# A change to a kernel

A Trainium2 kernel in raw Bass. Each change is traced through the code before it is run; then its result is given, and at the end why.

## The inputs

From the reference program:

~~~python
kernel_name = 'mk_adaln_d1_jaxref_r4_ba4b26'
_drawn_inputs = setup_inputs
def setup_inputs(seed: int=0):
    np.random.seed(seed)
    _w = jnp.asarray
    def _L0_attn_setup():
        import jax, jax.numpy as jnp
        import numpy as np
        NUM_HEADS = 16
        key = jax.random.key(seed)
        k1, k2, k3, k4 = jax.random.split(key, 4)
        B, N, D = (4, 512, 256)
        inputs = jax.random.normal(k1, (B, N, D), dtype=jnp.float32)
        w_in = jax.random.normal(k2, (3 * D, D), dtype=jnp.float32) * D ** (-0.5)
        w_out = jax.random.normal(k3, (D, D), dtype=jnp.float32) * D ** (-0.5)
        b_out = jax.random.normal(k4, (D,), dtype=jnp.float32) * 0.02
        return {'inputs': inputs, 'w_in': w_in, 'w_out': w_out, 'b_out': b_out}
    _L0_attn_in = _L0_attn_setup()
    def _L0_ffn_setup():
        import jax, jax.numpy as jnp
        import numpy as np
        DIM = 256
        def _reference_tuple_inner(x, W_r, W_k, W_v, mu_r, mu_k):
            B, T, C = x.shape
            x_prev = jnp.concatenate([jnp.zeros((B, 1, C), x.dtype), x[:, :-1, :]], axis=1)
            xr = mu_r * x + (1.0 - mu_r) * x_prev
            xk = mu_k * x + (1.0 - mu_k) * x_prev
            r = jax.nn.sigmoid(jnp.einsum('btc,dc->btd', xr, W_r))
            k = jnp.einsum('btc,dc->btd', xk, W_k)
            k_act = jnp.square(jax.nn.relu(k))
            out = r * jnp.einsum('btc,dc->btd', k_act, W_v)
            new_state = x[:, -1, :]
            return (out, new_state)
        key = jax.random.key(seed)
        ks = jax.random.split(key, 6)
        B, T, C = (8, 512, DIM)
        x = jax.random.normal(ks[0], (B, T, C), dtype=jnp.float32)
        s = 1.0 / np.sqrt(C)
        W_r = jax.random.uniform(ks[1], (C, C), jnp.float32, -s, s)
        W_k = jax.random.uniform(ks[2], (C, C), jnp.float32, -s, s)
        W_v = jax.random.uniform(ks[3], (C, C), jnp.float32, -s, s)
        mu_r = jax.random.uniform(ks[4], (C,), jnp.float32)
        mu_k = jax.random.uniform(ks[5], (C,), jnp.float32)
        return {'x': x, 'W_r': W_r, 'W_k': W_k, 'W_v': W_v, 'mu_r': mu_r, 'mu_k': mu_k}
    _L0_ffn_in = _L0_ffn_setup()
    _L0_c = _w((lambda *s: np.random.randn(*s).astype(np.float32) * 0.05)(8, 256))
    _L0_wmod = _w((lambda *s: np.random.randn(*s).astype(np.float32) * 0.05)(256, 6 * 256) * 256 ** (-0.5))
    _d = {'L0_attn_inputs': _L0_attn_in['inputs'], 'L0_attn_w_in': _L0_attn_in['w_in'], 'L0_attn_w_out': _L0_attn_in['w_out'], 'L0_attn_b_out': _L0_attn_in['b_out'], 'L0_ffn_W_r': _L0_ffn_in['W_r'], 'L0_ffn_W_k': _L0_ffn_in['W_k'], 'L0_ffn_W_v': _L0_ffn_in['W_v'], 'L0_ffn_mu_r': _L0_ffn_in['mu_r'], 'L0_ffn_mu_k': _L0_ffn_in['mu_k'], 'L0_c': _L0_c, 'L0_wmod': _L0_wmod}
    _x0 = _d['L0_attn_inputs']
    _d['L0_attn_inputs'] = jax.random.normal(jax.random.fold_in(jax.random.key(seed), 1), (8, 1024, 256), dtype=_x0.dtype)
    del _x0
    return _d
def setup_inputs(seed=0):
    import zlib
    import numpy as np
    out = dict(_drawn_inputs(seed))
    spreads = {}
    factors = {'L0_attn_b_out': 25.454,
     'L0_ffn_W_r': 8.0,
     'L0_ffn_W_k': 3.02,
     'L0_ffn_W_v': 2.769,
     'L0_ffn_mu_r': 8.0,
     'L0_ffn_mu_k': 5.006}
    for name, (base, spread) in spreads.items():
        noise = np.random.default_rng([zlib.crc32(name.encode()), seed]).standard_normal(out[name].shape)
        drawn = base * np.exp(spread * noise) if base else spread * noise
        out[name] = jnp.asarray(drawn.astype(out[name].dtype))
    for name, factor in factors.items():
        out[name] = (out[name] * factor).astype(out[name].dtype)
    return out
~~~

## The kernel

This version passes the check below. Parts that the changes do not touch are left out, as marked.

~~~python
from contextlib import ExitStack
import concourse.bass as bass
from concourse import mybir
F32 = mybir.dt.float32
F32R = mybir.dt.float32r
BF16 = mybir.dt.bfloat16
I32 = mybir.dt.int32
ALU = mybir.AluOpType
ACT = mybir.ActivationFunctionType
AX_X = mybir.AxisListType.X
P = 128
B, N, D, H = 8, 1024, 256, 16
HD = D // H
KC = D // P
NT = N // P
G = 4
HALF = 512
QT = 256
STEPS = 12
COL_BANKS, ROW_BANKS = 2, 4
# ... lines 21 to 23 left out
Q_PARTS = (0, 0, 1)
K_PARTS = (0, 1, 0)
ROWS = len(Q_PARTS) * HD
MROWS = 2
ROW_TILE = 64
# ... lines 29 to 34 stand in the diff
    return ((0, 2), (1, 3)) if width <= QT else ((0,), (1,), (2,), (3,))
COL_HEADS = [bank_heads(q1 - q0) for q0, q1, _ in COL_STEPS]
COL_FIRST = [sum(len(n) for n in COL_HEADS[:t]) for t in range(STEPS + 1)]
COLS = COL_FIRST[STEPS]
def row_units():
    units = []
    for i in range(NT):
        spans = [(0, P * (i + 1))] if i < 4 else [(0, HALF), (HALF, P * (i + 1))]
        for second, (k0, k1) in enumerate(spans):
            units += [(i, heads, k0, k1, second) for heads in bank_heads(k1 - k0)]
    return units
# ... lines 46 to 48 left out
ORDER = ROW_UNITS[:MT0] + ["mt0"] + ROW_UNITS[MT0:]
MT1 = len(ORDER)
UNITS = MT1 + 1
PER_STEP = [4, 4, 4, 4, 5, 2, 4, 4, 2, 4, 2, 2]
assert sum(PER_STEP) == len(ORDER)
V_EARLY, V_STEPS, QK_STEPS, T_STEPS = (7, 9), (0, 3), (4, 5, 7, 8), (3, 5, 7, 9)
BACK_UNITS = ("out", "norm", "recept", "key", "value")
BACK_STEPS = dict(zip(BACK_UNITS, (2, 6, 10, 11, 13)))
BACK_END = 16
TAIL_START = (8, 11, 15, 18)
TAIL_TICKS = TAIL_START[-1] + BACK_END - STEPS
W_QK, W_V, W_R, W_K, W_F, W_O = 0, 1024, 1536, 2048, 2560, 3072
W_FIXED, W_ALL = 3072, 3584
def build(nc, x, w_in_t, w_out_t, b_out, w_r_t, w_k_t, w_v_t, mu_r, mu_k, c_t, wmod, out):
    x_tiles = x.rearrange("b (t p) c -> b p t c", p=P)
    out_tiles = out.rearrange("b (t p) c -> b p t c", p=P)
    def wait(eng, sem, value):
        if not (isinstance(value, int) and value <= 0):
            eng.wait_ge(sem, value)
    with ExitStack() as ctx:
        def sb(name, shape, dt=F32):
            return ctx.enter_context(nc.sbuf_tensor(name, shape, dt))
        def ps(name, shape, dt=F32):
            return ctx.enter_context(nc.psum_tensor(name, shape, dt))
        def sem(name):
            return ctx.enter_context(nc.semaphore(name))
        passed = {name: sem(f"passed_{name}") for name in ("sp", "pool", "dve")}
        def wait_apart(eng, name, semaphore, value):
            if not (isinstance(value, int) and value <= 0):
                eng.wait_ge(semaphore, value)
                eng.sem_inc(passed[name], 1)
# ... lines 80 to 82 left out
        dense_ps = ps("dense_ps", [P, 2, QT])
        dense_flat = dense_ps[:].rearrange("p a n -> p (a n)")
# ... lines 85 to 90 left out
        neg_half = sb("neg_half", [P, NT])
        mod_t = sb("mod_t", [P, B * 8])
        w_out = sb("w_out", [P, KC, D])
        gates_att = sb("gates_att", [P, 2, D])
        gates_mix = sb("gates_mix", [P, D])
        q_stack = [sb(f"q_stack{i}", [P, 2, G // 2, HALF], F32R) for i in range(2)]
        k_stack = [sb(f"k_stack{i}", [P, 2, G // 2, HALF], F32R) for i in range(2)]
        q_parts = [sb(f"q_part{i}", [P, N], F32R) for i in range(2)]
# ... lines 99 to 106 stand in the diff
        att = sb("att", [P, KC, N])
        sums = [sb(f"sums{i}", [P, G * HALF // 32]) for i in range(2)]
        recips = sb("recips", [P, KC, HALF])
        att_n = sb("att_n", [P, KC, N])
        o_hi = sb("o_hi", [P, KC, QT], F32R)
        o_lo = sb("o_lo", [P, KC, QT], F32R)
        xa = sb("xa", [P, NT, D])
# ... lines 114 to 119 left out
        h_full = sb("h_full", [P, KC, QT])
# ... lines 121 to 128 left out
        rstd_c = sb("rstd_c", [P, 2])
        shift_c = sb("shift_c", [P, 2])
        xn_c = sb("xn_c", [P, 2, D])
# ... lines 132 to 140 left out
        gate_rows = nc.dram_tensor("gate_rows", (B, 3 * D), F32, kind="Internal").ap()
        recip_rows = [nc.dram_tensor(f"recip_rows{i}", (H, HALF), F32, kind="Internal").ap() for i in range(2)]
        w_qk_loaded = sem("w_qk_loaded")
        w_loaded = sem("w_loaded")
# ... lines 145 to 151 stand in the diff
        consts_zero = sem("consts_zero")
        consts_done = sem("consts_done")
        w_hi_done = sem("w_hi_done")
        setup_chain = sem("setup_chain")
# ... lines 156 to 165 left out
        max_chain = sem("max_chain")
        max_split = sem("max_split")
# ... lines 168 to 181 left out
        var_a_done = sem("var_a_done")
        rstd_a_done = sem("rstd_a_done")
        shift_a_done = sem("shift_a_done")
        xn_a_done = sem("xn_a_done")
# ... lines 186 to 191 stand in the diff
        gates_mix_in = sem("gates_mix_in")
        out_stored_tail = sem("out_stored_tail")
        xq_in = [sem(f"xq_in{i}") for i in range(2)]
        xb_done = sem("xb_done")
# ... lines 196 to 204 left out
        shift_c_done = sem("shift_c_done")
        xn_c_done = sem("xn_c_done")
# ... lines 207 to 223 left out
        stats_first = first_small[:, 0:6 * NT].rearrange("p (t i) -> p t i", t=NT)
        mv_first = first_small[:, 64:64 + 2 * NT].rearrange("p (t i) -> p t i", t=NT)
        var_first = first_small[:, 96:96 + NT]
        rstd_first = first_small[:, 128:128 + NT]
        xn_first = att[:].rearrange("p c n -> p (c n)").rearrange("p (t d) -> p t d", t=NT)
# ... lines 229 to 231 left out
        gate_val = xn_c[0:B, :, :].rearrange("p a n -> p (a n)")
# ... lines 233 to 236 left out
        def attends(kind):
            return kind in ("start", "second", "mid", "last")
        def fronts(kind):
            return kind in ("first", "start", "second", "mid")
        def backs(kind):
            return kind in ("second", "mid", "last", "drain")
# ... lines 243 to 256 left out
        def timeline(b, kind):
            if kind == "drain":
                for t in range(TAIL_TICKS):
                    at = [(b - 1, G - 1, t + STEPS)] + [(b, s, t + STEPS - TAIL_START[s]) for s in range(G)]
                    yield 0, t, [(bb, s, u) for bb, s, u in at if 0 <= u < BACK_END]
                return
            for s in range(G):
                for t in range(STEPS):
                    at = []
# ... lines 266 to 285 left out
        def quarters(b, s):
            return b * G + (s - G)
# ... lines 288 to 312 left out
        def dense_units(b, kind):
            units = []
# ... lines 315 to 323 left out
        BEFORE = {"start": "first", "second": "start", "mid": "second", "last": "mid", "drain": "last"}
        def row_groups(t):
            first = sum(PER_STEP[:t])
            units = list(range(first, first + PER_STEP[t]))
            return units[:2], units[2:]
        def residual(bb, s):
            return xa[:, 2 * s:2 * s + 2, :] if bb == B else xq[s % 2][:]
# ... lines 331 to 338 left out
        def _(sp):
# ... lines 340 to 360 left out
            def fill_stacks(b, s, half, sides):
# ... lines 362 to 365 left out
                for side in sides:
                    stack, parts, which = ((q_stack, q_parts, Q_PARTS), (k_stack, k_parts, K_PARTS))[side]
                    for r, part in enumerate(which):
                        for odd in range(2):
                            at, lo = ROW_TILE * odd + HD * r, 64 * (s % 2) + 32 * odd
# ... lines 371 to 373 left out
            def place_max(stack, half):
                for part in range(MROWS):
                    for odd in range(2):
                        row, lo = ROW_TILE * odd + MAX_AT + part, 8 * (2 * part + odd)
                        sp.dma_start(stack[row:row + 1, half].rearrange("p g n -> p (g n)").bitcast(F32),
                                     max_rows[half][lo:lo + 8, :].bitcast(F32)).then_inc(max_placed[half], 16)
# ... lines 380 to 400 left out
            def store_tail(s):
                sp.wait_ge(out_done, quarters(B, s) + 1)
                sp.dma_start(out_tiles[B - 1:B, :, 2 * s:2 * s + 2, :], residual(B, s)).then_inc(out_stored_tail, 16)
# ... lines 404 to 411 left out
            def body(b, kind):
                for s in range(1 if kind == "drain" else G):
# ... lines 414 to 437 left out
                    if attends(kind):
# ... lines 439 to 444 left out
                    if fronts(kind) if s >= 2 else attends(kind):
                        fill_stacks(b, s + 2, 0, (0,) if kind == "first" and s == 2 else (0, 1))
                    if attends(kind) and s == G - 1:
# ... lines 448 to 455 left out
        def _(pool):
# ... lines 457 to 474 left out
            def open_first():
                pool.wait_ge(mv_a_done, 4)
                nc.gpsimd.tensor_scalar(var_first, mv_first[:, :, 1], EPS, None, ALU.add).then_inc(var_a_done, 4)
                pool.wait_ge(var_a_done, 4)
                nc.gpsimd.tensor_tensor(rstd_first, var_first, neg_half[:], ALU.pow).then_inc(rstd_a_done, 4)
                pool.wait_ge(rstd_a_done, 4)
# ... lines 481 to 487 stand in the diff
                nc.gpsimd.memset(v_ones[:], 1.0).then_inc(ones_done, 1)
                pool.wait_ge(ones_done, 1)
            def rstd(var, mv, out_t, shift, mv_done, var_done, rstd_done, shift_done, xn_done, count):
                wait_apart(pool, "pool", mv_done, count)
                wait(pool, xn_done, count - 1)
                nc.gpsimd.tensor_scalar(shift[:], mv[:, :, 0], -1.0, None, ALU.mult)
                nc.gpsimd.tensor_scalar(var[:], mv[:, :, 1], EPS, None, ALU.add).then_inc(var_done, 1)
                pool.wait_ge(var_done, count)
                nc.gpsimd.tensor_tensor(out_t[:], var[:], neg_half[:, 0:2], ALU.pow).then_inc(rstd_done, 1)
                pool.wait_ge(rstd_done, count)
                nc.gpsimd.tensor_tensor(shift[:], shift[:], out_t[:], ALU.mult).then_inc(shift_done, 1)
            def select(b, s, t):
                wait_apart(pool, "pool", exp_done, exp_index(b, s, COL_FIRST[t + 1]))
# ... lines 501 to 503 left out
            def front(b, kind, s, t):
                if s == 1 and fronts(kind) and attends(kind) and t + 1 in T_STEPS:
                    k = T_STEPS.index(t + 1)
                    rstd(var_a, mv_a, rstd_a, shift_a, mv_a_done, var_a_done, rstd_a_done, shift_a_done, xn_a_done,
                         b * 4 + (4 + k + 1))
                unit = front_unit(b, kind, s, t - 2)
                if unit and unit[0] == "transposed":
                    _, k, count = unit
                    cols = slice(QT * k, QT * (k + 1))
                    pool.wait_ge(free["transposed"], count)
                    nc.gpsimd.tensor_tensor(h_lo[:, :, cols], h_full[:], h_hi[:, :, cols].bitcast(F32),
                                            ALU.subtract).then_inc(h_lo_done, 1)
            def gate_out_weights(b):
                pool.wait_ge(gates_att_in, (b + 1) * 16)
                pool.wait_ge(ready["transposed"], b * 4 + (8 if b < B - 1 else 4))
                wait(pool, w_out_done, b)
                g = gates_att[:, 0:1, :].broadcast_to([P, KC, D])
                nc.gpsimd.tensor_tensor(gated[:], w_out[:], g, ALU.mult).then_inc(w_gated, 1)
                pool.wait_ge(w_gated, b + 1)
                wait(pool, ready["out"], b * G)
                hi, lo = (w[:, W_O:W_ALL].rearrange("p (k n) -> p k n", k=KC) for w in (w_hi, w_lo))
                nc.gpsimd.tensor_copy(hi, gated[:]).then_inc(w_out_hi_done, 1)
                pool.wait_ge(w_out_hi_done, b + 1)
                nc.gpsimd.tensor_tensor(lo, gated[:], hi.bitcast(F32), ALU.subtract).then_inc(w_out_done, 1)
            def back(b, s, u):
                q = quarters(b, s)
                tail = b == B
                xr = residual(b, s)
                if u == 2 and not tail:
                    pool.wait_ge(o_hi_done, q + 1)
                    nc.gpsimd.tensor_tensor(o_lo[:], att_n[:, :, QT * s:QT * (s + 1)], o_hi[:].bitcast(F32),
                                            ALU.subtract).then_inc(o_lo_done, 1)
                if u == (0 if tail else 2):
# ... lines 537 to 539 left out
                    nc.gpsimd.tensor_tensor(xr, xr, gb, ALU.add).then_inc(xb_done, 1)
# ... lines 541 to 543 left out
                if u == 8:
# ... lines 545 to 551 left out
                    pool.wait_ge(free["norm"], q + 1)
                    nc.gpsimd.tensor_tensor(h2_diff[:], now[:, :, 1:1 + QT], now[:, :, 0:QT],
                                            ALU.subtract).then_inc(diff_done, 1)
                if u == 10:
                    wait(pool, ready["key"], q)
                    for m in range(2):
                        pool.wait_ge(mix_hi_done, q * 2 + (m + 1))
                        nc.gpsimd.tensor_tensor(mix_lo[:, m], mixed[:, m], mix_hi[:, m].bitcast(F32),
                                                ALU.subtract).then_inc(mix_lo_done, 1)
                if u == 13 and not tail:
                    pool.wait_ge(k_hi_done, q + 1)
                    nc.gpsimd.tensor_tensor(k_lo[:], k_sq[:], k_hi[:].bitcast(F32), ALU.subtract
                                            ).then_inc(k_lo_done, 1)
                if u == 15:
                    if s == 0:
                        pool.wait_ge(gates_mix_in, b * 16)
                    pool.wait_ge(free["value"], q + 1)
                    gh = gates_mix[:].rearrange("p (a n) -> p a n", a=1).broadcast_to([P, 2, D])
                    nc.gpsimd.tensor_tensor(recept_of(b, s), recept_of(b, s), gh, ALU.mult).then_inc(scaled_done, 1)
                    if not tail:
                        pool.wait_ge(scaled_done, q + 1)
                        nc.gpsimd.tensor_tensor(xr, xr, mix_out[:], ALU.add).then_inc(out_done, 1)
# ... lines 574 to 576 left out
            def body(b, kind):
                for s, t, at in timeline(b, kind):
                    front(b, kind, s, t)
                    for item in at:
                        back(*item)
                    if t == 6 and s == G - 1 and attends(kind):
                        gate_out_weights(b)
                    if attends(kind) and t in DIAGONAL:
# ... lines 585 to 588 left out
        def _(act):
            act.wait_ge(cond_loaded, 32)
            nc.scalar.activation(c_tanh, c_sb, ACT.Tanh, scale=0.5).then_inc(tanh_done, 1)
            act.wait_ge(w_qk_loaded, 16)
            nc.scalar.activation(w_hi[:, W_QK:W_V], w_raw[:, W_QK:W_V], ACT.Copy).then_inc(w_qk_hi_done, 1)
            def open_first():
                act.wait_ge(setup_done, 1)
                for k in range(4):
                    act.wait_ge(ready["transposed"], k + 1)
                    dense = row_ps[k][:].rearrange("p (c n) -> p c n", c=KC)
# ... lines 599 to 605 stand in the diff
                    cols = slice(HALF * half, HALF * (half + 1))
                    for side in range(2):
                        act.wait_ge(ready["qk"], 2 * half + side + 1)
                        nc.scalar.activation((q_parts, k_parts)[side][0][:, cols], qk_banks[side], ACT.Copy
                                             ).then_inc(part1_done, 1)
                    act.wait_ge(free["qk"], 2 * (half + 1))
                    for r, part in enumerate(K_PARTS):
                        for odd in range(2):
                            at = ROW_TILE * odd + HD * r
                            nc.scalar.dma_start(k_stack[0][at:at + HD, half].bitcast(F32),
                                                k_parts[part][32 * odd:32 * odd + 32, cols].bitcast(F32)
                                                ).then_inc(stack_filled[0][half], 16)
                act.wait_ge(ones_done, 1)
                for k in range(2):
                    act.wait_ge(ready["v"], k + 1)
                    nc.scalar.activation(v_ones[:, 2 * k:2 * k + 2, :, :, 0],
                                         v_banks[k].rearrange("p (a h d) -> p a h d", a=2, h=H), ACT.Copy
                                         ).then_inc(free["v"], 1)
            def exps(b, s, t, c):
                q0, q1, _ = COL_STEPS[t]
                heads = COL_HEADS[t][c - COL_FIRST[t]]
                n = len(heads)
                act.wait_ge(cols_ready, exp_index(b, s, c) + 1)
                if c == COL_FIRST[t]:
                    wait(act, val_done, val_index(b, s, t) - 1)
                bank, _ = bank_of(COLS * s + c, COLS * G, COL_BANKS)
                nc.scalar.activation(weights[:, t % 2, heads[0]:heads[-1] + 1:2, 0:q1 - q0],
                                     col_ps[bank][:, 0:n * (q1 - q0)].rearrange("p (h q) -> p h q", h=n),
                                     ACT.Exp, scale=SCALE).then_inc(exp_done, 1)
            def copy_values(b, s, half):
                act.wait_ge(val_done, val_index(b, s, 12 if half else 4))
                wait(act, att_placed[half], (b * G + s) * 32)
                nc.scalar.activation(val_out[half][:], val_ps[:], ACT.Copy).then_inc(val_copied, 1)
            def front(b, kind, s, t):
                unit = front_unit(b, kind, s, t - 1)
                if not unit:
                    return
                name, k, count = unit
                act.wait_ge(ready[name], count)
                if name == "v":
                    last_use = val_index(b, 0, 0) if k >= 2 else val_index(b, G, 0)
                    wait(act, val_done, last_use - (6 - 2 * k if k < 3 else 0))
                    nc.scalar.activation(v_ones[:, 2 * k:2 * k + 2, :, :, 0],
                                         dense_ps[:].rearrange("p a (h d) -> p a h d", h=H), ACT.Copy
                                         ).then_inc(free["v"], 1)
                if name == "qk":
                    if k % 4 == 0:
                        for i in range(2):
                            for half in range(2):
                                wait(act, stack_filled[i][half], (b * 2 + (1 if s == 0 else 2)) * FILL)
                    side, half = (q_parts, k_parts)[k % 2], k % 4 // 2
# ... lines 657 to 671 stand in the diff
                    last = nc.scalar.activation(dst[:, i, :], src[:, i, :], ACT.Identity, bias=shift[:, i:i + 1],
# ... lines 673 to 680 stand in the diff
            def empty_dense(b, s, u):
                q = quarters(b, s)
                if u == 7:
                    act.wait_ge(ready["norm"], q + 1)
                    dense = dense_of(b, s)
                    mod = mod_t[:, 8 * b - 4:8 * b]
                    for c in range(KC):
                        last = nc.scalar.activation(h2[s % 2][:, c, 1:1 + QT], dense[:, c, :], ACT.Identity,
                                                    bias=mod[:, c:c + 1], scale=mod[:, 2 + c:3 + c])
                    last.then_inc(free["norm"], 1)
                if u == 11:
                    act.wait_ge(ready["recept"], q + 1)
                    wait(act, out_done, q - 1 if b == B and s else q)
                    nc.scalar.activation(recept_of(b, s), dense_of(b, s), ACT.Tanh, scale=0.5).then_inc(free["recept"], 1)
# ... lines 695 to 709 stand in the diff
                        act.wait_ge(mixed_done, q * 2 + (m + 1))
                        nc.scalar.activation(mix_hi[:, m], mixed[:, m], ACT.Copy).then_inc(mix_hi_done, 1)
                if u == 12:
                    act.wait_ge(free["key"], q + 1)
                    wait(act, ready["value"], q)
                    nc.scalar.activation(k_sq[:], relu_of(b), ACT.Square)
                    nc.scalar.activation(k_hi[:], relu_of(b), ACT.Square).then_inc(k_hi_done, 1)
            def body(b, kind):
                for s, t, at in timeline(b, kind):
# ... lines 719 to 725 stand in the diff
                    if t == 4 and attends(kind):
# ... lines 727 to 733 stand in the diff
        def _(dve):
            for i in range(2):
                for odd in range(2):
                    rows = slice(ROW_TILE * odd + 32, ROW_TILE * (odd + 1))
                    nc.vector.memset(k_stack[i][rows].bitcast(F32), 1.0)
                nc.vector.memset(max_parts[i][:].bitcast(F32), 0.0)
            dve.wait_ge(tanh_done, 1)
            nc.vector.scalar_tensor_tensor(c_silu, c_tanh, 1.0, c_sb, ALU.add, ALU.mult).then_inc(setup_chain, 1)
            dve.wait_ge(setup_chain, 1)
            nc.vector.tensor_scalar(c_silu, c_silu, 0.5, None, ALU.mult).then_inc(silu_done, 1)
            def open_first():
                dve.wait_ge(xa_in, 16)
                for i in range(NT):
# ... lines 747 to 749 left out
                for i in range(NT):
# ... lines 751 to 753 left out
                nc.vector.tensor_tensor(w_lo[:, W_QK:W_V], w_raw[:, W_QK:W_V], w_hi[:, W_QK:W_V].bitcast(F32),
                                        ALU.subtract).then_inc(w_qk_done, 1)
                dve.wait_ge(rstd_a_done, 4)
                for i in range(NT):
                    last = nc.vector.tensor_scalar(xn_first[:, i, :], xa[:, i, :], mv_first[:, i, 0:1],
                                                   rstd_first[:, i:i + 1], ALU.subtract, ALU.mult)
# ... lines 760 to 762 left out
                mods = mod_t[:].rearrange("p (b i) -> p b i", i=8)
                nc.vector.tensor_copy(mods, col_ps[0][:, 0:8 * B].rearrange("p (i b) -> p b i", b=B)
                                      ).then_inc(setup_chain, 1)
                dve.wait_ge(setup_chain, 2)
                for i in (2, 6):
                    last = nc.vector.tensor_scalar(mods[:, :, i:i + 2], mods[:, :, i:i + 2], 1.0, None, ALU.add)
# ... lines 769 to 780 stand in the diff
                for half in range(2):
                    cols = slice(HALF * half, HALF * (half + 1))
                    for side in range(2):
                        parts = (q_parts, k_parts)[side]
                        dve.wait_ge(part1_done, 2 * half + side + 1)
                        nc.vector.tensor_tensor(parts[1][:, cols], qk_banks[side], parts[0][:, cols].bitcast(F32),
                                                ALU.subtract).then_inc(free["qk"], 1)
                    if half == 0:
                        gates()
            def gates():
# ... lines 791 to 793 left out
                nc.vector.tensor_scalar(gate_abs, gate_val, -1.0, None, ALU.mult).then_inc(setup_chain, 1)
                nc.vector.tensor_scalar(gate_sgn, gate_val, 0.0, 2.0, ALU.is_ge, ALU.mult).then_inc(setup_chain, 1)
# ... lines 796 to 799 left out
                nc.vector.tensor_scalar(gate_sgn, gate_sgn, -1.0, None, ALU.add).then_inc(setup_chain, 1)
                dve.wait_ge(setup_chain, 7)
                nc.vector.tensor_tensor(gate_val, gate_abs, gate_sgn, ALU.mult).then_inc(setup_chain, 1)
                dve.wait_ge(setup_chain, 8)
                dve.wait_ge(small_loaded, 64)
                dve.wait_ge(h_lo_done, 4)
                nc.vector.tensor_copy(gate_out[:, 0, :], gate_val[:, 0:D])
                nc.vector.tensor_tensor(gate_out[:, 1, :], gate_val[:, 0:D], b_rows, ALU.mult)
                nc.vector.tensor_scalar(gate_out[:, 2, :], gate_val[:, D:2 * D], 0.5, None, ALU.mult
                                        ).then_inc(gates_done, 1)
            def maximum(b, s, u):
                at = unit_index(b, s, u)
                bank = row_ps[bank_of(UNITS * ((s + 1) % G) + u, UNITS * G, ROW_BANKS)[0]]
                dve.wait_ge(rows_ready, at + 1)
                if u == MT1 or ORDER[u] == "mt0":
                    half = int(u == MT1)
                    wait(dve, max_placed[half], (b * G + (s + 1)) * PLACED)
                    nc.vector.tensor_copy(max_rows[half][:], bank[0:2 * MROWS * 8, 0:P]).then_inc(max_done, 1)
# ... lines 818 to 824 stand in the diff
                    split_max(b, s, 0, at + 1)
                if u == MT1 - 1:
                    split_max(b, s, 1, at + 1)
# ... lines 828 to 845 stand in the diff
                    last = nc.vector.bn_stats(stats[:, i, :], src[:, i, :])
                last.then_inc(stats_done, 1)
                wait_apart(dve, "dve", stats_done, count)
# ... lines 849 to 851 left out
            def front(b, kind, s, t):
                if not (s == 1 and fronts(kind) and attends(kind)):
                    return
                if t + 2 in T_STEPS:
                    k = T_STEPS.index(t + 2)
                    if k == 0:
# ... lines 858 to 865 stand in the diff
                    cols = slice(HALF * half, HALF * (half + 1))
                    dve.wait_ge(part1_done, count)
                    nc.vector.tensor_tensor(side[1][:, cols], dense_flat, side[0][:, cols].bitcast(F32),
                                            ALU.subtract).then_inc(free["qk"], 1)
# ... lines 870 to 872 left out
            def empty_dense(b, s, u):
                q = quarters(b, s)
                if u == 3:
                    xr = residual(b, s)
                    dve.wait_ge(xb_done, q + 1)
                    dve.wait_ge(ready["out"], q + 1)
                    nc.vector.tensor_tensor(xr, xr, dense_of(b, s), ALU.add).then_inc(free["out"], 1)
                if u == 14:
                    dve.wait_ge(ready["value"], q + 1)
                    wait(dve, out_done, q - 1 if b == B and s else q)
                    nc.vector.scalar_tensor_tensor(recept_of(b, s), recept_of(b, s), 1.0, dense_of(b, s), ALU.add, ALU.mult
                                                   ).then_inc(free["value"], 1)
            def mix(b, s, u, m):
                q = quarters(b, s)
                if u == 8:
                    if m == 0:
                        dve.wait_ge(diff_done, q + 1)
                        wait(dve, mix_lo_done, q * 2)
                    for c in range(KC):
                        last = nc.vector.scalar_tensor_tensor(
                            mixed[:, m, c, :], h2_diff[:, c, :], mus[:, m, c:c + 1],
                            h2[s % 2][:, c, 0:QT], ALU.mult, ALU.add)
                    last.then_inc(mixed_done, 1)
            def back(b, s, u):
                q = quarters(b, s)
                xr = residual(b, s)
                tail = b == B
                if u == 0 and s in ((0, 2) if tail else (0, 1)):
                    half = int(s > 0)
                    dve.wait_ge(recip_in[half], b * 32)
                    wait(dve, o_lo_done, quarters(b, 0) - (0 if half else 2))
                    cols = slice(HALF * half, HALF * (half + 1))
                    nc.vector.tensor_tensor(att_n[:, :, cols], att[:, :, cols], recips[:], ALU.mult
                                            ).then_inc(att_done, 1)
                if tail and u == 2:
                    dve.wait_ge(o_hi_done, q + 1)
                    nc.vector.tensor_tensor(o_lo[:], att_n[:, :, QT * s:QT * (s + 1)], o_hi[:].bitcast(F32),
                                            ALU.subtract).then_inc(o_lo_done, 1)
                if tail and u == 13:
                    dve.wait_ge(k_hi_done, q + 1)
                    nc.vector.tensor_tensor(k_lo[:], k_sq[:], k_hi[:].bitcast(F32), ALU.subtract).then_inc(k_lo_done, 1)
                if tail and u == 15:
                    dve.wait_ge(scaled_done, q + 1)
                    nc.vector.tensor_tensor(xr, xr, recept_of(b, s), ALU.add).then_inc(out_done, 1)
                if u == 4:
                    dve.wait_ge(free["out"], q + 1)
                    layernorm_stats(xr, stats_c, mv_c, stats_c_done, mv_c_done, shift_c_done, q + 1)
            def body(b, kind):
                for s, t, at in timeline(b, kind):
                    early, late = row_groups(t) if has_rows(kind, s) else ([], [])
                    if t == 0 and attends(kind):
# ... lines 924 to 930 stand in the diff
                        maximum(b, s, u)
                    for item in at:
                        mix(*item, 0)
                    for u in late:
                        maximum(b, s, u)
                    for item in at:
                        mix(*item, 1)
                        back(*item)
                    front(b, kind, s, t)
                    if t == (6 if kind == "last" else 8) and s == G - 1 and attends(kind):
# ... lines 941 to 946 left out
        def _(pe):
            pe.wait_ge(silu_done, 1)
            silu = c_silu.rearrange("p (k b) -> p k b", k=KC)
            for i, col in enumerate((0, P, D, D + P, 3 * D, 3 * D + P, 4 * D, 4 * D + P)):
                for c in range(KC):
                    last = nc.tensor.matmul(col_ps[0][:, B * i:B * (i + 1)], wmod_sb[:, c, col:col + P], silu[:, c, :],
                                     start=(c == 0), stop=(c == KC - 1))
            last.then_inc(mod_ready, 1)
            def gate_sums():
                for i, col in enumerate((2 * D, 5 * D)):
                    for c in range(KC):
                        last = nc.tensor.matmul(val_ps[0:B, D * i:D * (i + 1)], silu[:, c, :],
                                                wmod_sb[:, c, col:col + D], start=(c == 0), stop=(c == KC - 1),
# ... lines 960 to 964 left out
            def score_columns(b, s, t, c):
                q0, q1, j = COL_STEPS[t]
                if c in (0, COL_FIRST[4]):
                    pe.wait_ge(max_placed[t // 4], b * (PLACED * G) + PLACED * (s + 1))
                pair = COL_HEADS[t][c - COL_FIRST[t]:c - COL_FIRST[t] + 2]
                for i in range(len(pair[0])):
                    for odd, heads in enumerate(pair):
                        bank, ago = bank_of(COLS * s + c + odd, COLS * G, COL_BANKS)
                        if i == 0:
                            wait(pe, exp_done, exp_index(b, s, c + odd) + (1 - ago))
                        rows = slice(ROW_TILE * odd, ROW_TILE * (odd + 1))
                        last = nc.tensor.matmul(col_ps[bank][:, i * (q1 - q0):(i + 1) * (q1 - q0)],
                                                stack_at(k_stack[s % 2], rows, heads[i], P * j, P * (j + 1)),
# ... lines 978 to 981 left out
            def row_bank(b, s, u):
                number, ago = bank_of(UNITS * ((s + 1) % G) + u, UNITS * G, ROW_BANKS)
                wait(pe, max_done, unit_index(b, s, u) + (1 - ago))
                return row_ps[number]
            def turn_max(b, s, u):
                half = int(u == MT1)
                bank = row_bank(b, s, u)
                pe.wait_ge(max_split, b * (2 * G) + (2 * (s + 1) + half + 1))
                nc.tensor.transpose(bank[:, 0:P], max_parts[half][:].bitcast(F32), ident[:]).then_inc(rows_ready, 1)
            def row_pair(b, s, u):
                if u in (0, FIRST_HALF):
                    pe.wait_ge(stack_filled[(s + 1) % 2][int(u > 0)], (b * 2 + ((s + 1) // 2 + 1)) * FILL)
                i, _, k0, k1, _ = ORDER[u]
# ... lines 995 to 1021 left out
            def values(b, s, t):
                q0, q1, j = COL_STEPS[t]
                base = 0 if t < 4 else HALF
                if t in DIAGONAL:
                    pe.wait_ge(sel_done, b * (8 * G) + (8 * s + DIAGONAL.index(t) + 1))
                else:
                    pe.wait_ge(exp_done, exp_index(b, s, COL_FIRST[t + 1]))
                if t in (0, 4):
                    wait(pe, val_copied, b * (2 * G) + (2 * s + t // 4))
                if s == 0 and t in (0, 2, 8, 10):
                    pe.wait_ge(free["v"], b * 4 + {0: 1, 2: 2, 8: 3, 10: 4}[t])
# ... lines 1033 to 1047 left out
            def qk_unit(dense, chunk, k):
                side, half = k % 2, k // 2
                at = D * side + P * chunk
# ... lines 1051 to 1071 left out
            def open_first():
                pe.wait_ge(consts_done, 3)
                for k in range(4):
                    pe.wait_ge(xn_a_done, k + 1)
                    transposes(row_ps[k][:].rearrange("p (c n) -> p c n", c=KC), xn_first[:, 2 * k:2 * k + 2, :]
                               ).then_inc(ready["transposed"], 1)
                gate_sums()
                pe.wait_ge(w_qk_done, 1)
                for k in range(4):
                    pe.wait_ge(h_lo_done, 2 * (k // 2 + 1))
                    wait(pe, free["qk"], k - 1)
                    qk_unit(qk_banks[k % 2], 0, k).then_inc(ready["qk"], 1)
                pe.wait_ge(w_done, 1)
                pe.wait_ge(setup_done, 1)
                for k in range(2):
                    v_unit(v_banks[k], k).then_inc(ready["v"], 1)
                pe.wait_ge(free["v"], 2)
            def front(unit):
                name, k, count = unit
                if name == "v":
                    last = v_unit(dense_flat, k)
                if name == "qk":
                    if k == 0:
                        pe.wait_ge(h_lo_done, (count - 1) // 2 + 4)
                    last = qk_unit(dense_flat, k // 4, k % 4)
                if name == "transposed":
                    pe.wait_ge(xn_a_done, count)
                    last = transposes(dense_ps[:], xn_a)
                last.then_inc(ready[name], 1)
            def back(b, s, u):
                unit = back_unit(b, s, u)
                if not unit:
                    return
                name, count = unit
                dense = dense_of(b, s)
                if b == B:
                    if name == "out":
                        pe.wait_ge(max_done, unit_index(B - 1, G - 2, MT1) + 1)
                    else:
                        before = BACK_UNITS[BACK_UNITS.index(name) - 1]
                        pe.wait_ge(free[before], count)
                if name == "out":
                    pe.wait_ge(o_lo_done, count)
# ... lines 1115 to 1117 left out
                if name == "norm":
                    pe.wait_ge(xn_c_done, count)
                    last = transposes(dense, xn_c)
                if name == "recept":
                    pe.wait_ge(mix_lo_done, count * 2 - 1)
                    last = tokens_times(dense, mix_hi[:, 0], mix_lo[:, 0], W_R)
                if name == "key":
                    pe.wait_ge(mix_lo_done, count * 2)
# ... lines 1126 to 1129 left out
                if name == "value":
                    pe.wait_ge(k_lo_done, count)
                    last = tokens_times(dense, k_hi[:], k_lo[:], W_F)
                last.then_inc(ready[name], 1)
# ... lines 1134 to 1139 left out
            def body(b, kind):
# ... lines 1141 to 1144 left out
                def claim_dense():
                    if before[0]:
                        pe.wait_ge(free[before[0][2]], before[0][3])
                    before[0] = dense.pop(0)
                for s, t, at in timeline(b, kind):
# ... lines 1150 to 1152 left out
                    unit = front_unit(b, kind, s, t)
# ... lines 1154 to 1202 left out
~~~

## The check

Each version is built for the chip and then run in the instruction-level simulator with its race detector on. The run must end, and the outputs must be finite and agree with the reference within bounds. A version can fail by a data race, a semaphore race, a deadlock, NaN or inf, wrong values, a read of memory that it has not written, or a refusal by the build. The simulator fills memory that was never written with NaN and refuses most reads of bytes that still belong to an earlier tile. The race detector takes semaphore waits and drains, with what follows from them, as order. Queue order serves between TensorE's matmuls and transposes, except in the row-tile case below; on another engine it does not order a compute instruction's write after an earlier compute instruction's read, whatever the distance. It also counts as data races, when nothing orders them, two engines on one PSUM bank and 32-partition quadrant, reads included; two matmuls from different row tiles of one tiling mode into one bank and quadrant; and two Pool instructions in which different Q7 cores both read or both write the same 16 partitions, the cores being counted from each operand's start partition. A wait on an engine's compute instruction covers its earlier compute instructions. Most reads of SBUF or PSUM bytes last written under another tensor's name are refused, padding included.

## Change 1, to the kernel above

~~~diff
--- before.py
+++ after.py
@@ -29,6 +29,7 @@
 MAX_AT = ROW_TILE - MROWS
 FILL = 2 * 2 * len(Q_PARTS) * 16
 PLACED = 2 * MROWS * 16
+MAX_COLS = (32, 48, 64)
 COL_STEPS = [(P * j, HALF, j) for j in range(4)] + [(max(HALF, P * j), N, j) for j in range(NT)]
 DIAGONAL = [t for t, (q0, _, j) in enumerate(COL_STEPS) if q0 == P * j]
 def bank_heads(width):
@@ -99,8 +100,6 @@
         k_parts = [sb(f"k_part{i}", [P, N], F32R) for i in range(2)]
         v_ones = sb("v_ones", [P, NT, H, HD, 2])
         weights = sb("weights", [P, 2, G, HALF])
-        max_a = sb("max_a", [P, NT, G])
-        max_b = sb("max_b", [P, 4, G])
         max_parts = [sb(f"max_parts{i}", [P, P], F32R) for i in range(2)]
         max_rows = [sb(f"max_rows{i}", [2 * MROWS * 8, P], F32R) for i in range(2)]
         val_out = [sb(f"val_out{i}", [P, HALF]) for i in range(2)]
@@ -145,7 +144,6 @@
         w_qk_hi_done = sem("w_qk_hi_done")
         w_qk_done = sem("w_qk_done")
         w_done = sem("w_done")
-        h_first_done = sem("h_first_done")
         gates_ready = sem("gates_ready")
         small_loaded = sem("small_loaded")
         cond_loaded = sem("cond_loaded")
@@ -186,6 +184,7 @@
         kinds = ("transposed", "qk", "v") + BACK_UNITS
         ready = {k: sem(f"ready_{k}") for k in kinds}
         free = {k: sem(f"free_{k}") for k in kinds}
+        h_hi_done = sem("h_hi_done")
         h_lo_done = sem("h_lo_done")
         part1_done = sem("part1_done")
         gates_att_in = sem("gates_att_in")
@@ -481,7 +480,7 @@
                 pool.sem_inc(shift_a_done, 4)
                 for k in range(4):
                     cols = slice(QT * k, QT * (k + 1))
-                    wait_apart(pool, "pool", h_first_done, k + 1)
+                    wait_apart(pool, "pool", free["transposed"], k + 1)
                     nc.gpsimd.tensor_tensor(h_lo[:, :, cols], h_first[:, :, cols], h_hi[:, :, cols].bitcast(F32),
                                             ALU.subtract).then_inc(h_lo_done, 1)
                 pool.wait_ge(w_done, 1)
@@ -599,7 +598,7 @@
                     for c in range(KC):
                         last = nc.scalar.activation(h_hi[:, c, QT * k:QT * (k + 1)], dense[:, c, :], ACT.Identity,
                                                     bias=mod_t[:, c:c + 1], scale=mod_t[:, 2 + c:3 + c])
-                    last.then_inc(free["transposed"], 1)
+                    last.then_inc(h_hi_done, 1)
                 act.wait_ge(w_loaded, 64)
                 nc.scalar.activation(w_hi[:, W_V:W_FIXED], w_raw[:, W_V:W_FIXED], ACT.Copy).then_inc(w_hi_done, 1)
                 for half in range(2):
@@ -657,15 +656,11 @@
                     nc.scalar.activation(side[0][:, HALF * half:HALF * (half + 1)], dense_flat, ACT.Copy
                                          ).then_inc(part1_done, 1)
                 if name == "transposed":
-                    wait(act, h_lo_done, count - 1)
                     mod = mod_t[:, 8 * (b + 1):8 * (b + 1) + 4]
-                    for c in range(KC):
-                        nc.scalar.activation(h_full[:, c, :], dense_ps[:, c, :], ACT.Identity,
-                                             bias=mod[:, c:c + 1], scale=mod[:, 2 + c:3 + c])
                     for c in range(KC):
                         last = nc.scalar.activation(h_hi[:, c, QT * k:QT * (k + 1)], dense_ps[:, c, :],
                                                     ACT.Identity, bias=mod[:, c:c + 1], scale=mod[:, 2 + c:3 + c])
-                    last.then_inc(free["transposed"], 1)
+                    last.then_inc(h_hi_done, 1)
             def normalise(src, rstd, shift, dst, shift_done, done, count):
                 act.wait_ge(shift_done, count)
                 for i in range(2):
@@ -673,8 +668,8 @@
                                                 scale=rstd[:, i:i + 1])
                 last.then_inc(done, 1)
             def normalise_next(b, kind, s, t):
-                if s == 1 and fronts(kind) and attends(kind) and t + 1 in T_STEPS:
-                    k = T_STEPS.index(t + 1)
+                if s == 1 and fronts(kind) and attends(kind) and t in T_STEPS:
+                    k = T_STEPS.index(t)
                     count = b * 4 + (4 + k + 1)
                     wait(act, ready["transposed"], count - 1)
                     normalise(xa[:, 2 * k:2 * k + 2, :], rstd_a, shift_a, xn_a, shift_a_done, xn_a_done, count)
@@ -695,15 +690,17 @@
                 if u == 12:
                     act.wait_ge(ready["key"], q + 1)
                     nc.scalar.activation(relu_of(b), dense_of(b, s), ACT.Relu).then_inc(free["key"], 1)
+            def between(b, s, u):
+                q = quarters(b, s)
+                if u == 6:
+                    wait(act, ready["norm"], q)
+                    normalise(residual(b, s), rstd_c, shift_c, xn_c, shift_c_done, xn_c_done, q + 1)
             def split(b, s, u):
                 q = quarters(b, s)
                 if u == 1:
                     act.wait_ge(att_done, b * 2 - (1 if s < 2 else 0))
                     wait(act, ready["out"], q)
                     nc.scalar.activation(o_hi[:], att_n[:, :, QT * s:QT * (s + 1)], ACT.Copy).then_inc(o_hi_done, 1)
-                if u == 5:
-                    wait(act, ready["norm"], q)
-                    normalise(residual(b, s), rstd_c, shift_c, xn_c, shift_c_done, xn_c_done, q + 1)
                 if u == 9:
                     wait(act, ready["key"], q)
                     for m in range(2):
@@ -719,7 +716,13 @@
                     front(b, kind, s, t)
                     for item in at:
                         empty_dense(*item)
-                    for c in range(COL_FIRST[t], COL_FIRST[t + 1]) if attends(kind) else ():
+                    units = range(COL_FIRST[t], COL_FIRST[t + 1]) if attends(kind) else ()
+                    for c in units[:2]:
+                        exps(b, s, t, c)
+                    for item in at:
+                        between(*item)
+                    normalise_next(b, kind, s, t)
+                    for c in units[2:]:
                         exps(b, s, t, c)
                     if t == 0 and has_late(kind, s):
                         copy_values(*((b - 1, G - 1) if s == 0 else (b, s - 1)), 1)
@@ -727,7 +730,6 @@
                         copy_values(b, s, 0)
                     for item in at:
                         split(*item)
-                    normalise_next(b, kind, s, t)
             open_first()
             pipeline(nc.scalar, body)
         @block.vector
@@ -769,12 +771,12 @@
                 last.then_inc(setup_done, 1)
                 dve.wait_ge(setup_done, 1)
                 for k in range(4):
-                    dve.wait_ge(free["transposed"], k + 1)
+                    dve.wait_ge(h_hi_done, k + 1)
                     dense = row_ps[k][:].rearrange("p (c n) -> p c n", c=KC)
                     for c in range(KC):
                         last = nc.vector.tensor_scalar(h_first[:, c, QT * k:QT * (k + 1)], dense[:, c, :],
                                                        mod_t[:, 2 + c:3 + c], mod_t[:, c:c + 1], ALU.mult, ALU.add)
-                    last.then_inc(h_first_done, 1)
+                    last.then_inc(free["transposed"], 1)
                 dve.wait_ge(w_hi_done, 1)
                 nc.vector.tensor_tensor(w_lo[:, W_V:W_FIXED], w_raw[:, W_V:W_FIXED],
                                         w_hi[:, W_V:W_FIXED].bitcast(F32), ALU.subtract).then_inc(w_done, 1)
@@ -818,7 +820,9 @@
                     return
                 i, heads, k0, k1, second = ORDER[u]
                 first = 2 * (heads[0] % 2) + heads[0] // 2
-                dest = (max_b[:, i - 4] if second else max_a[:, i])[:, first:first + len(heads)]
+                half = i // 4
+                col = MAX_COLS[half + second] + 4 * first + i % 4
+                dest = max_parts[half][:, col:col + 4 * len(heads) - 3:4].bitcast(F32)
                 nc.vector.reduce_max(dest, bank[:, 0:len(heads) * (k1 - k0)].rearrange(
                     "p (h k) -> p h k", h=len(heads)), AX_X).then_inc(max_done, 1)
                 if u == FIRST_HALF - 1:
@@ -828,18 +832,19 @@
             def split_max(b, s, half, upto):
                 chain = b * (3 * G) + (3 * (s + 1) + half)
                 dve.wait_ge(max_done, upto)
-                src = max_a[:, 4 * half:4 * half + 4]
                 parts = max_parts[half]
+                whole = parts[:, MAX_COLS[0]:MAX_COLS[0] + 16].bitcast(F32)
                 if half:
-                    nc.vector.tensor_tensor(src, src, max_b[:], ALU.max).then_inc(max_chain, 1)
+                    spans = parts[:, MAX_COLS[1]:MAX_COLS[1] + 32].bitcast(F32)
+                    nc.vector.reduce_max(whole, spans.rearrange("p (n c) -> p c n", n=2), AX_X).then_inc(max_chain, 1)
                     chain = chain + 1
                     dve.wait_ge(max_chain, chain)
-                hi, lo = (parts[:, 16 * part:16 * part + 16].rearrange("p (g i) -> p i g", g=G)
-                          for part in range(MROWS))
-                nc.vector.tensor_scalar(hi, src, -1.0, None, ALU.mult).then_inc(max_chain, 1)
-                dve.wait_ge(max_chain, chain + 1)
-                nc.vector.scalar_tensor_tensor(lo, src, -1.0, hi.bitcast(F32), ALU.mult,
-                                               ALU.subtract).then_inc(max_split, 1)
+                pairs = parts[:, 0:64].bitcast(F32).rearrange("p (n c) -> p c n", n=2)[:, 0:16, :]
+                with nc.allow_low_precision("each output is one part of two, rounded as a part"):
+                    nc.vector.tensor_reduce(parts[:, 0:16], whole.rearrange("p (c n) -> p c n", n=1), AX_X, ALU.max,
+                                            negate=True).then_inc(max_chain, 1)
+                    dve.wait_ge(max_chain, chain + 1)
+                    nc.vector.tensor_reduce(parts[:, 16:32], pairs, AX_X, ALU.add, negate=True).then_inc(max_split, 1)
             def layernorm_stats(src, stats, mv, stats_done, mv_done, shift_done, count):
                 wait(dve, shift_done, count - 1)
                 for i in range(2):
@@ -858,8 +863,17 @@
                         dve.wait_ge(xa_in, b * 16 + 32)
                     layernorm_stats(xa[:, 2 * k:2 * k + 2, :], stats_a, mv_a, stats_a_done, mv_a_done, shift_a_done,
                                     b * 4 + (4 + k + 1))
-            def rest_of_qk(b, kind, s, t):
+            def rest_of_front(b, kind, s, t):
                 unit = front_unit(b, kind, s, t - 1)
+                if unit and unit[0] == "transposed":
+                    _, k, count = unit
+                    mod = mod_t[:, 8 * (b + 1):8 * (b + 1) + 4]
+                    dve.wait_ge(h_hi_done, count)
+                    wait(dve, h_lo_done, count - 1)
+                    for c in range(KC):
+                        last = nc.vector.tensor_scalar(h_full[:, c, :], dense_ps[:, c, :], mod[:, 2 + c:3 + c],
+                                                       mod[:, c:c + 1], ALU.mult, ALU.add)
+                    last.then_inc(free["transposed"], 1)
                 if unit and unit[0] == "qk":
                     _, k, count = unit
                     side, half = (q_parts, k_parts)[k % 2], k % 4 // 2
@@ -924,7 +938,7 @@
                         maximum(b, s - 1, MT1)
                     for u in early[:1]:
                         maximum(b, s, u)
-                    rest_of_qk(b, kind, s, t)
+                    rest_of_front(b, kind, s, t)
                     for item in at:
                         empty_dense(*item)
                     for u in early[1:]:
~~~

### Trace

1. Hunks in order.
 - `MAX_COLS = (32, 48, 64)`: column bases in `max_parts`.
 - `max_a`, `max_b` removed.
 - `h_first_done` removed; `h_hi_done` added.
 - Opening Pool: waits `free["transposed"]`. Opening ACT: increments `h_hi_done`.
 - Steady ACT "transposed": the `h_full` activations and the `h_lo_done` wait go.
 - `normalise_next`: `t` instead of `t + 1`. `split` at u=5 becomes `between` at u=6. ACT body: two exps, then both normalisations, then the other exps.
 - Opening DVE: waits `h_hi_done`, increments `free["transposed"]`.
 - `maximum`: writes strided columns of `max_parts[half]`.
 - `split_max`: three reductions.
 - `rest_of_front`: DVE now writes `h_full`.

2. Columns written by `maximum`. Heads (0,2) give `first` 0, (1,3) give 2; single heads 0,1,2,3 give 0,2,1,3. For i=0: half 0, col = 32 + 0 + 0, slice 32:37:4, two elements 32 and 36, matching `len(heads)`. For (1,3): 40 and 44. A single head gives col:col+1:4, one element. For i=7, second span, head 3: 64+12+3 = 79, inside 128. Tiles i<4 have one span, so half 0 uses 32..47. Tiles i=4..7 all have two spans, so 48..63 and 64..79 are both full before the split. Every column is written.

3. Does the output order match? Before, `hi` column was 4g+i with g the `first` order. Now column 32+4g+i reduces to column 4g+i. In half 1, `spans` (n=2, c=16) pairs 48+c with 64+c, and the result goes to 32+c. `pairs` takes 0:64 as n=2, c=32, cut to c<16: columns c and 32+c, that is hi and whole. Negated sum is -(hi + whole), equal to the old -src - hi. The `negate` of a max over one element is -src whether the input or output is negated; the sum is the same either way. The result shapes are [P,16] from [P,16,1] and [P,16,2]. The F32R outputs of both reductions lie inside `allow_low_precision`; the first reduction and the maxima write an F32 view. The operands are SBUF or PSUM with one tensor input, legal for the Vector engine.

4. Read after write on DVE. The Trainium skill's Vector page says that queue order does not make a same-engine read safe. `dve.wait_ge(max_done, upto)` covers the maxima; `dve.wait_ge(max_chain, chain)` covers whole; `chain + 1` covers hi. Counts: half 0 adds 1 from base 3(s+1); half 1 adds 2 from 3(s+1)+1. Three per s, as `3 * G` needs.

5. Does the transpose, which reads all 128 columns, now meet DVE's running writes at 32..79? `turn_max` waits for `max_split`, which follows every write of that half. The next write to `max_parts[0]` is u=0 of the next s. Before it DVE runs `maximum` of "mt0", which does `dve.wait_ge(rows_ready, at + 1)` on the transpose. Between the split at FIRST_HALF-1 and mt0, units have i≥4 and write only `max_parts[1]`. For half 1, `maximum(b, s - 1, MT1)` stands at t == 0 ahead of `early[:1]` and waits for its transpose. Earlier DVE reads (split) are ordered through `max_split`, PE and `rows_ready`. Closed, the writes of `whole` and hi included.

6. Initial contents. The memset to 0.0 covers all columns, and the `setup_chain` wait after it covers the memset before the first `reduce_max`. Columns beyond 31 now hold finite scores; transposed they land in rows 32.. of the bank, and only `bank[0:2 * MROWS * 8, 0:P]`, rows 0..31, is copied. Transposed, they stay finite.

7. Opening handshake. ACT reads `row_ps[k]`, increments `h_hi_done` to k+1; DVE waits for that, so the two engines are apart on the bank; DVE then writes `h_first` and increments `free["transposed"]`. Pool waits for k+1 there, which implies both `h_first` and `h_hi`. After four trips both semaphores stand at 4. Each semaphore has one incrementing engine, so no wait can be met by another's increments.

8. Steady handshake at b=0, count 5. ACT waits `ready["transposed"]` 5, writes `h_hi`, `h_hi_done`=5. DVE waits 5 and `h_lo_done` 4, writes `h_full`, `free`=5. Pool waits 5 and increments `h_lo_done` to 5. Count 6 then waits for 5, so Pool's read of `h_full` is over before the rewrite. PE reclaims `dense_ps` on `free`, by then past both readers. The mid case b, k=2 is the same with count 4b+7.

9. ACT lost the `h_lo_done` wait. Is overwriting `h_hi` of quarter k ordered after Pool's read of it one batch ago? PE's qk unit k=0 waits for `h_lo_done` of all four quarters of that batch (`(count - 1) // 2 + 4`; the opening waits for 4), and the next transposes follow on PE; ACT waits for them. Pool may still read quarter k-1, whose columns are disjoint. PE's own reads of `h_hi` issued before the transposes are covered by the same wait. Closed.

10. Numerics: DVE's mult-then-add may differ from ACT's fused form in the last bit. `h_lo = h_full - h_hi` absorbs that, and the opening already pairs the engines so. `mod` is indexed 8(b+1)+2+c for scale and +c for shift, the same columns as before; a [P,1] scalar is legal.

11. Deadlock over the h chain? T_STEPS 3,5,7,9. The Pool unit for T runs at T+2, DVE at T+1. DVE at T+1 needs Pool's unit of T-2, done at step T. Pool at T+2 needs DVE at T+1. DVE's wait on ACT's front of the same step has the form it already has for "qk" with `part1_done`. No cycle.

12. Normalisation moved later. DVE statistics run at T-2, Pool `rstd` at T-1, ACT now at T. Pool's `rstd` waits `xn_a_done` count-1, met by ACT at T-2. For the back part, ACT at u=6 feeds PE "norm" at BACK_STEPS 6, and `free["norm"]` follows at u=7. In the drain, starts are at least 3 apart: s=1 reaches u=4 at tick 15, s=0 has u=6 at tick 14. `ready["norm"]` q is met earlier. Fine.

13. Can PE wait for `xn_a_done` or `xn_c_done` before issuing the first two score units of the step, which ACT now takes first? `score_columns` issues a pair at a time and there are two column banks, so `units[:2]` is exactly one pair; at t=3 (width 128) it is all of them. The order in PE's body is left out, so this remains open. The split at two units needs only one pair ahead of the dense unit. Later pairs wait for exps 0 and 1, which ACT issues before normalising, so they do not lock by themselves. Slicing `()` or a range is legal.

14. Weighing. The max path, the h handshake and the semaphore counts close. The riskiest new access is DVE writing columns 32..79 of a tile that PE transposes whole; `dve.wait_ge(rows_ready, at + 1)` closes it. The remaining risks are a PE order that is not printed and the builder's handling of the reductions. The forecast is a pass.

Verdict before the run: it passes the check (chance of passing: 82 in 100).

### Result

The version passed the check. It also gave the right result on a Trainium2 chip.

## Why change 1 passed

A near version deadlocked:

~~~text
DeadlockException: Deadlock detected!
simulate(): machine quiescent with 14 timeline(s) still parked — deadlock:
  Core 0: DVE waits for ACT, ACT waits for PE, PE waits for DVE.
  Core 0: DVE is stuck at I-8969 (EventSemaphore, just before kernel.py:875): h_hi_done (Sem169) is 1 and must be >= 5. ACT I-4443 (Activation, kernel.py:662) would add 1, but comes 9 instructions after I-4429, where ACT is stuck; 26 more instructions would add to it.
[cut]
~~~

From that version to this one:

~~~diff
--- before.py
+++ after.py
@@ -145,5 +145,4 @@
         w_qk_done = sem("w_qk_done")
         w_done = sem("w_done")
-        h_first_done = sem("h_first_done")
         gates_ready = sem("gates_ready")
         small_loaded = sem("small_loaded")
@@ -482,5 +481,5 @@
                 for k in range(4):
                     cols = slice(QT * k, QT * (k + 1))
-                    wait_apart(pool, "pool", h_first_done, k + 1)
+                    wait_apart(pool, "pool", free["transposed"], k + 1)
                     nc.gpsimd.tensor_tensor(h_lo[:, :, cols], h_first[:, :, cols], h_hi[:, :, cols].bitcast(F32),
                                             ALU.subtract).then_inc(h_lo_done, 1)
@@ -600,5 +599,5 @@
                         last = nc.scalar.activation(h_hi[:, c, QT * k:QT * (k + 1)], dense[:, c, :], ACT.Identity,
                                                     bias=mod_t[:, c:c + 1], scale=mod_t[:, 2 + c:3 + c])
-                    last.then_inc(free["transposed"], 1)
+                    last.then_inc(h_hi_done, 1)
                 act.wait_ge(w_loaded, 64)
                 nc.scalar.activation(w_hi[:, W_V:W_FIXED], w_raw[:, W_V:W_FIXED], ACT.Copy).then_inc(w_hi_done, 1)
@@ -773,10 +772,10 @@
                 dve.wait_ge(setup_done, 1)
                 for k in range(4):
-                    dve.wait_ge(free["transposed"], k + 1)
+                    dve.wait_ge(h_hi_done, k + 1)
                     dense = row_ps[k][:].rearrange("p (c n) -> p c n", c=KC)
                     for c in range(KC):
                         last = nc.vector.tensor_scalar(h_first[:, c, QT * k:QT * (k + 1)], dense[:, c, :],
                                                        mod_t[:, 2 + c:3 + c], mod_t[:, c:c + 1], ALU.mult, ALU.add)
-                    last.then_inc(h_first_done, 1)
+                    last.then_inc(free["transposed"], 1)
                 dve.wait_ge(w_hi_done, 1)
                 nc.vector.tensor_tensor(w_lo[:, W_V:W_FIXED], w_raw[:, W_V:W_FIXED],
~~~

The easiest place to break was the count of `h_hi_done`. Steady DVE code runs `dve.wait_ge(h_hi_done, count)`, and the first count is b * 4 + (4 + k + 1) = 5 at b=0, k=0, so the four opening quarters must be counted as well. The opening ACT line `last.then_inc(h_hi_done, 1)` supplies those four, and the first steady quarter makes 5.

The near version opened with ACT incrementing `free["transposed"]` and DVE `h_first_done`. `h_hi_done` therefore started the steady part at 0. One steady quarter made it 1, and the message says exactly that: `h_hi_done` "is 1 and must be >= 5". DVE then never writes `h_full` or increments `free["transposed"]`. PE waits for DVE, and ACT waits for PE, so the next increment, I-4443, is never reached. The message gives the cycle but not PE's wait.

The passing version moves both signals together. DVE's opening increments of `free["transposed"]` keep that count at 4, and Pool's `wait_apart` on it still follows the write of `h_first`. The rule comes from the code: a semaphore waited for by absolute count needs every earlier increment that the count includes. The max columns are safe by `dve.wait_ge(rows_ready, at + 1)`.

The trace in hindsight. The forecast was right. Steps 7 and 8 decided it: four opening increments leave both semaphores at 4, and the first steady count is 5; the near run shows the value 1 without them. Step 13 rested on PE's left-out order and stayed open; the pass settles that no cycle arises there, and that the builder takes the reductions into F32R parts. Step 11's claim of no cycle is also confirmed, though its wait order was only partly printed. The chip run was reported right as well.

To carry over. When a hand-off in a steady loop gets a new semaphore with absolute counts, check that the opening code increments that same semaphore as often as the first count assumes, and that the old semaphore's count is still fed.
